# A change to a kernel

A Trainium2 kernel in raw Bass. Each change is traced through the code before it is run; then its result is given, and at the end why.

## The inputs

From the reference program:

~~~python
kernel_name = 'mk_prb_d4_jaxref_r8_e15e8f'
~~~

The reference program's inputs, by name, type and shape:

~~~text
L0_attn_x: float32 [4, 1024, 128]
L0_attn_ln_w: float32 [128]
L0_attn_ln_b: float32 [128]
L0_attn_f_inW: float32 [512, 128]
L0_attn_f_convW: float32 [256, 1, 4]
L0_attn_f_convb: float32 [256]
L0_attn_f_xprojW: float32 [40, 256]
L0_attn_f_dtW: float32 [256, 8]
L0_attn_f_dtb: float32 [256]
L0_attn_f_A_log: float32 [256, 16]
L0_attn_f_Dskip: float32 [256]
L0_attn_f_outW: float32 [128, 256]
L0_attn_b_inW: float32 [512, 128]
L0_attn_b_convW: float32 [256, 1, 4]
L0_attn_b_convb: float32 [256]
L0_attn_b_xprojW: float32 [40, 256]
L0_attn_b_dtW: float32 [256, 8]
L0_attn_b_dtb: float32 [256]
L0_attn_b_A_log: float32 [256, 16]
L0_attn_b_Dskip: float32 [256]
L0_attn_b_outW: float32 [128, 256]
L0_attn_proj_W: float32 [128, 256]
L0_attn_proj_b: float32 [128]
L0_ffn_gate_w: float32 [8, 128]
L0_ffn_gate_b: float32 [8]
L0_ffn_expert_w: float32 [8, 128, 128]
L0_ffn_expert_b: float32 [8, 128]
L1_attn_w_q: float32 [128]
L1_attn_w_k: float32 [128]
L1_attn_w_v: float32 [128]
L1_attn_w_o: float32 [128]
L1_ffn_w1: float32 [8, 512, 128]
L1_ffn_b1: float32 [8, 512]
L1_ffn_w2: float32 [8, 128, 512]
L1_ffn_b2: float32 [8, 128]
L2_attn_W_in: float32 [812, 128]
L2_attn_W_out: float32 [128, 256]
L2_attn_dt_bias: float32 [4]
L2_attn_B_bias: float32 [4, 128]
L2_attn_C_bias: float32 [4, 128]
L2_attn_B_norm_w: float32 [128]
L2_attn_C_norm_w: float32 [128]
L2_attn_D_param: float32 [4]
L2_ffn_weight: float32 [128, 128]
L2_ffn_alpha: float32 [1]
L2_ffn_bias: float32 [128]
L3_attn_W_qkv: float32 [128, 384]
L3_attn_b_qkv: float32 [384]
L3_attn_W_out: float32 [128, 128]
L3_attn_b_out: float32 [128]
L3_ffn_router_w: float32 [8, 128]
L3_ffn_w1: float32 [8, 512, 128]
L3_ffn_b1: float32 [8, 512]
L3_ffn_w2: float32 [8, 128, 512]
L3_ffn_b2: float32 [8, 128]
~~~

## The kernel

This version passes the check below. Parts that the changes do not touch are left out, as marked.

~~~python
import itertools
from contextlib import ExitStack
import numpy as np
import concourse.bass as bass
from concourse import mybir
from concourse.alu_op_type import AluOpType as ALU
ACT = mybir.ActivationFunctionType
F32 = mybir.dt.float32
BF16 = mybir.dt.bfloat16
AX_X = mybir.AxisListType.X
ds = bass.ds
P = 128
B, S, D = 4, 1024, 128
# ... lines 14 to 58 left out
    def done(self, ins, name):
        self.emitted.append(name)
        assert self.order[:len(self.emitted)] == self.emitted, (name, self.order[len(self.emitted) - 1])
        ins.then_inc(self.sem, 1)
    def close(self):
        assert self.emitted == self.order, self.order[len(self.emitted):]
class Kit:
# ... lines 66 to 68 left out
        self.nc, self.ctx, self.ins, self.out = nc, ctx, ins, out
# ... lines 70 to 72 left out
    def sem(self, name):
        return self.ctx.enter_context(self.nc.semaphore(name))
    def sb(self, name, shape, dt=F32, ctx=None):
        return (ctx or self.ctx).enter_context(self.nc.sbuf_tensor(name, shape, dt))
def when(eng, steps, name, *rounds):
    eng.wait_ge(steps.sem, steps.at(name, *rounds))
def hold(k, eng):
    eng.sem_inc(k.held, 1)
class Stream:
    def __init__(self, k, name, names, lead=2):
        self.names, self.lead = names, lead
        self.sem, self.next = k.sem(name), 0
    def seed(self, eng):
        eng.sem_inc(self.sem, self.lead * len(self.names))
    def at(self, name, n):
        return n * len(self.names) + (self.lead * len(self.names) + self.names.index(name) + 1)
    def done(self, ins, name):
        assert self.names[self.next] == name, (self.names[self.next], name)
        self.next = (self.next + 1) % len(self.names)
        ins.then_inc(self.sem, 1)
SMALL = 12
def load_stage(k):
    nc, ins = k.nc, k.ins
    k.x_tm = k.sb("x_tm", [P, NT, D])
# ... lines 97 to 99 left out
    k.ones = k.sb("ones", [P, P])
# ... lines 101 to 104 left out
    with nc.Block() as block:
        @block.sync
        def _(sp):
            x = ins["x"].rearrange("b (j p) d -> p (b j) d", p=P)
            for g, loaded in enumerate(k.s_x):
                sp.dma_start(k.x_tm[:, g * 4:g * 4 + 4, :], x[:, g * 4:g * 4 + 4, :]).then_inc(loaded, 16)
# ... lines 111 to 131 left out
def norm_stage(k, tag, src, keep=None, loads=None):
    nc = k.nc
    with ExitStack() as ctx:
        stats = k.sb(f"{tag}_stats", [P, NT, 6], ctx=ctx)
        tmp = k.sb(f"{tag}_tmp", [P, 6, NT], ctx=ctx)
        xn = k.sb(f"{tag}_xn", [P, 2, 4, D], ctx=ctx)
# ... lines 138 to 221 left out
    def done(self, ins, name, i):
        self.count += 1
        assert self.count == self.at(name, i), (name, i)
        ins.then_inc(self.sem, 1)
def mamba_weights(k, ctx, E):
    ins = k.ins
    sb = lambda x, shape, dt=F32: k.sb("m_" + x, shape, dt, ctx=ctx)
    W = {"inz": sb("inw_z", [P, 2, DI]), "wk": E["wk"],
# ... lines 230 to 241 left out
        E[name] = flat3(W["hC"][:, 1])[:, at:at + size]
# ... lines 243 to 264 left out
    nc, ins = k.nc, k.ins
    with ExitStack() as ctx:
        sb = lambda x, shape, dt=F32: k.sb("f0_" + x, shape, dt, ctx=ctx)
# ... lines 268 to 422 left out
def mamba_stage(k, pad, W, E):
    nc, ins = k.nc, k.ins
    with ExitStack() as ctx:
        sb = lambda x, shape, dt=F32: k.sb("m_" + x, shape, dt, ctx=ctx)
# ... lines 427 to 476 left out
        with nc.Block() as block:
            @block.sync
            def _(sp):
# ... lines 480 to 483 left out
                for n in range(NST):
# ... lines 485 to 489 left out
                    sp.dma_start(rowB[:, n % 4, :], bc[i, s, chunk(i, x)].partition_broadcast(P)).then_inc(s_B[n % 4], 16)
# ... lines 491 to 495 left out
                    sp.dma_start(rowC[:, n % 4, :], bc[i, NS + s, chunk(i, x)].partition_broadcast(P)).then_inc(s_C[n % 4], 16)
# ... lines 497 to 610 left out
            def _(act):
                act.activation(An[:], An[:], ACT.Exp).then_inc(setup_act, 1)
                act.wait_ge(setup_pe, 1)
                act.copy(wc[:].rearrange("p d c n -> p (d c n)"), ps[:, bankP, :]).then_inc(setup_act, 1)
                def inputs(i, c):
                    d = ITEMS[i][0]
                    for t in range(NT_S):
# ... lines 618 to 621 left out
                        A_PREP.done(act.activation(u[:, i % 2, c, t * CH:t * CH + CH], ps[:, bankP + 1 - t, :], ACT.Silu,
                                                   bias=col[:, d, 0, c:c + 1]), f"u{c}{t}", i)
# ... lines 624 to 630 left out
                def step_parts(i, c):
                    d = ITEMS[i][0]
                    for t in range(NT_S):
# ... lines 634 to 640 left out
                        A_PREP.done(act.activation(delta[:, i % 2, c, cols], ps[:, bankP + 1 - t, :], ACT.Relu,
                                                   bias=col[:, d, 1, c:c + 1]), f"relu{c}{t}", i)
                        A_PREP.done(act.activation(soft[:, c, cols], ps[:, bankP + 1 - t, :], ACT.Abs,
                                                   bias=col[:, d, 1, c:c + 1]), f"abs{c}{t}", i)
# ... lines 645 to 715 left out
            def _(pool):
# ... lines 717 to 723 left out
                def product(n):
# ... lines 725 to 730 left out
                    pool.tensor_tensor(dBx[:, n % NBUF], du[:, i % 2, :, chunk(i, x)],
                                       rowB[:, n % 4, :].unsqueeze(1).to_broadcast([P, HALF, CH]), ALU.mult).then_inc(dbx, 1)
# ... lines 733 to 755 left out
            def _(dve):
# ... lines 757 to 802 left out
                def weigh(n):
# ... lines 804 to 807 left out
                    dve.tensor_tensor(hC[:, n % NBUF], h[:, n % NBUF],
                                      ps[:, bankC, :].unsqueeze(1).to_broadcast([P, HALF, CH]), ALU.mult).then_inc(hc_dve, 1)
# ... lines 810 to 849 left out
def moe0_weights(k, ctx):
    ins = k.ins
    sb = lambda x, shape, dt=F32: k.sb("e0_" + x, shape, dt, ctx=ctx)
    E = {"wk": sb("conv_w", [P, 2, CONV, DI]), "eb": sb("expert_b", [P, NE]), "projb": sb("proj_b", [P, 1]),
# ... lines 854 to 859 left out
def moe0_stage(k, E, loads):
    nc = k.nc
    with ExitStack() as ctx:
        sb = lambda x, shape, dt=F32: k.sb("e0_" + x, shape, dt, ctx=ctx)
# ... lines 864 to 885 left out
        with nc.Block() as block:
# ... lines 887 to 923 left out
            def _(dve):
# ... lines 925 to 937 left out
                def residual(i):
# ... lines 939 to 941 left out
                    for j in range(i * 4, i * 4 + 4):
                        bn = dve.bn_stats(stats[:, j, :], k.x_tm[:, j, :])
                    V.done(bn, f"bn{i}")
                def statistics(h):
# ... lines 946 to 949 left out
                    V.done(dve.tensor_tensor(tmp[:, 1, at], me, mo, ALU.subtract), f"diff{h}")
# ... lines 951 to 961 left out
                V.done(dve.tensor_tensor(col[:], E["eb"][:], scale[:], ALU.mult), "bias")
# ... lines 963 to 971 left out
                for g in range(HP2, parts):
                    when(dve, T, f"tr{g - 4}")
                    for t in range(4):
                        j = g * 4 + t
                        w = dve.tensor_scalar(rows[:, g % 4, t, :], k.x_tm[:, j, :], mean[:, j:j + 1], rstd[:, j:j + 1],
                                              ALU.subtract, ALU.mult)
                    V.done(w, f"w{g}")
            @block.scalar
            def _(act):
                def relu(i, e):
# ... lines 982 to 985 left out
                    A.done(act.activation(r[:, n % 4, :], k.ps[:, n % 4, :], ACT.Relu, scale=scale[:, e:e + 1],
                                          bias=col[:, e:e + 1]), f"relu{i}{e}")
                def deviation(h):
                    at = slice(h * half, h * half + half)
                    when(act, V, f"var{h}")
                    A.done(act.activation(tmp[:, 5, at], tmp[:, 4, at], ACT.Sqrt, bias=k.eps), f"std{h}")
# ... lines 992 to 994 left out
                when(act, V, "bias")
# ... lines 996 to 1006 left out
            def _(pool):
                when(pool, V, "rstd0")
                for g in range(HP2):
                    for t in range(4):
                        j = g * 4 + t
                        w = pool.tensor_scalar(rows[:, g % 4, t, :], k.x_tm[:, j, :], mean[:, j:j + 1], rstd[:, j:j + 1],
                                               ALU.subtract, ALU.mult)
# ... lines 1014 to 1016 left out
HEADS, HD = 16, D // 16
# ... lines 1018 to 1043 left out
def layer1_weights(k, ctx):
    ins = k.ins
    sb = lambda x, shape, dt=F32: k.sb("l1_" + x, shape, dt, ctx=ctx)
    W = {"w": sb("w", [P, 4]), "head": sb("head", [P, P]), "w1": sb("w1", [P, NE, DFF]),
         "w2": sb("w2", [P, NE, FT, D]), "b1": sb("b1", [P, NE, FT]), "b2": sb("b2", [P, NE, D])}
    W["small"], W["expert"] = k.sem("l1_small"), [k.sem(f"l1_expert{e}") for e in range(NE)]
    def loads(sp):
# ... lines 1051 to 1054 left out
        for e, loaded in enumerate(W["expert"]):
            sp.dma_start(W["w1"][:, e, :], ins["L1f_w1T"][:, e, :]).then_inc(loaded, 16)
            sp.dma_start(W["w2"][:, e], ins["L1f_w2T"][:, e]).then_inc(loaded, 16)
            if e == 1:
                sp.dma_start(W["b2"][:], ins["L1f_b2"].partition_broadcast(P)).then_inc(W["small"], 16)
        sp.wait_ge(W["small"], 64)
    return W, loads
def layer1_stage(k, W, loads):
    nc = k.nc
    with ExitStack() as ctx:
        sb = lambda x, shape, dt=F32: k.sb("l1_" + x, shape, dt, ctx=ctx)
# ... lines 1066 to 1083 left out
        V = Steps(k, "dve", ["diff", "ste", "qk", "head", *[f"p{q}" for q in range(ahead)]] + [
            name for q, (i, n, m) in enumerate(order) for name in
            [f"p{q + ahead}"] * (q + ahead < NPAIR) + [f"bias{q - 1}"] * (1 <= q <= NE)
# ... lines 1087 to 1093 left out
        done = lambda q: [f"sign%d%d" % completed(q)] if completed(q) else []
# ... lines 1095 to 1103 left out
        with nc.Block() as block:
            block.sync(loads)
            @block.vector
            def _(dve):
# ... lines 1108 to 1110 left out
                def deviations(i):
# ... lines 1112 to 1115 left out
                    V.done(dve.tensor_tensor(tmp[:, 1, at], me, mo, ALU.subtract), f"diff{i}")
# ... lines 1117 to 1133 left out
                def bias(e):
                    x = k.x_tm[:].rearrange("p (b e) d -> p b e d", b=B)[:, :, e, :]
                    V.done(dve.tensor_tensor(x, x, W["b2"][:, e:e + 1, :].to_broadcast([P, B, D]), ALU.add), f"bias{e}")
                def add(e):
                    when(dve, V, f"bias{e}")
                    when(dve, T, f"attended{e}0")
                    x = k.x_tm[:].rearrange("p (b e) d -> p b e d", b=B)[:, :, e, :]
# ... lines 1141 to 1143 left out
                    for b in range(B):
                        bn = dve.bn_stats(stats[:, e, b, :], k.x_tm[:, b * NE + e, :])
                    V.done(bn, f"bn{e}")
                def through(i, n):
                    a = acc[:, n, i, :]
                    when(dve, A, f"sign{i}{n}")
                    V.done(dve.tensor_tensor(a, a, o[:, i, n, :], ALU.subtract), f"f{i}{n}")
# ... lines 1151 to 1155 left out
                V.done(dve.tensor_tensor(sg[:], sg[:], W["w"][:], ALU.subtract), "diff")
# ... lines 1157 to 1165 left out
                for q, (i, n, m) in enumerate(order):
                    if q + ahead < NPAIR:
                        product(q + ahead)
                    if 1 <= q <= NE:
                        bias(q - 1)
# ... lines 1171 to 1197 left out
                for e in late:
                    when(dve, T, f"tr{e - 4}")
                    for b in range(B):
                        w = dve.tensor_scalar(rows[:, e % 4, b, :], k.x_tm[:, b * NE + e, :], mean[:, e, b:b + 1],
                                              rstd[:, e, b:b + 1], ALU.subtract, ALU.mult)
# ... lines 1203 to 1256 left out
            def _(act):
                def gelu(e, f):
# ... lines 1259 to 1261 left out
                    A.done(act.activation(h[:, e % NHID, f, :], k.ps[:, bank_h + f % 2, :], ACT.Gelu,
                                          bias=W["b1"][:, e, f:f + 1]), f"gelu{e}{f}")
# ... lines 1264 to 1273 left out
                def deviation(i):
                    at = slice(i * PER_HALF, i * PER_HALF + PER_HALF)
                    when(act, V, f"var{i}")
                    A.done(act.activation(tmp[:, 5, at], tmp[:, 4, at], ACT.Sqrt, bias=k.eps), f"std{i}")
# ... lines 1278 to 1282 left out
                for e in early:
                    for b in range(B):
                        w = act.activation(rows[:, e, b, :], k.x_tm[:, b * NE + e, :], ACT.Identity, scale=rstd[:, e, b:b + 1],
                                           bias=shift[:, e, b:b + 1])
# ... lines 1287 to 1293 left out
            def _(pool):
                for i in range(HALVES):
                    for n in range(B - 1):
                        a = acc[:, n, i, :]
                        when(pool, A, f"sign{i}{n}")
                        G.done(pool.tensor_tensor(a, a, o[:, i, n, :], ALU.subtract), f"f{i}{n}")
# ... lines 1300 to 1302 left out
                        G.done(pool.tensor_tensor(a, a, sg[:, 3:4].to_broadcast([P, CH]), ALU.mult), f"h{i}{n}")
# ... lines 1304 to 1307 left out
NANG = 32
Z0, X0, B0, SM0 = 0, DI2, 2 * DI2, 2 * DI2 + 2 * P
NSM = 3 * H2 + NANG
CPB = S // P
# ... lines 1312 to 1316 left out
def mamba3_gates_stage(k, L):
    nc = k.nc
    with ExitStack() as ctx:
        sb = lambda x, shape, dt=F32: k.sb("g2_" + x, shape, dt, ctx=ctx)
# ... lines 1321 to 1323 left out
        ang, turn = (sb(x, [P, CPB, B, H2 * NANG]) for x in ("ang", "turn"))
# ... lines 1325 to 1327 left out
        wt, nw, keep = L["ternary"], L["norm_w"], L["keep"]
        winT = L["winT"]
        groups, pairs = NT // 4, CPB // 2
# ... lines 1331 to 1336 left out
        T = Steps(k, "pe", ["wsum", *of("x")[:early], *(f"sm{n}" for n in range(4)), *of("x")[early:2 * early],
                            *(f"z{n}" for n in range(2 * NCH)), "cum", "end", "shift", *of("x")[2 * early:],
                            *(f"th{c}" for c in range(CPB))])
        V = Steps(k, "dve", ["delta", *of("ss", "rs", "bcn")[:3 * early], "pre", "preA", "relu", "nabs",
                             "pos", "neg", "tern", "weff", "winD", "sp", "u1", "u1b", "corr",
                             *(f"ang{c}" for c in range(CPB)),
# ... lines 1343 to 1345 left out
        G = Steps(k, "pool", ["qz", *of("bcw")[:early], *(f"run{c}" for c in range(2, CPB)), *of("bcw")[early:], "cend"])
# ... lines 1347 to 1353 left out
        with nc.Block() as block:
# ... lines 1355 to 1359 left out
            def _(pe):
# ... lines 1361 to 1371 left out
                T.done(pe.matmul(k.ps[:, 7, 0:1], k.ones[:], wsum[:, 0:1], start=True, stop=True), "wsum")
# ... lines 1373 to 1393 left out
                T.done(pe.matmul(k.ps[:, 5, 0:NT * H2], k.ones[:], flat(L["adt"][:]), start=True, stop=True), "end")
# ... lines 1395 to 1401 left out
                for c in range(CPB):
# ... lines 1403 to 1411 left out
                    if c == 1:
                        mm = pe.matmul(o, k.ones[:], ang[:, 0], start=False, stop=True)
                    if c >= 2:
                        when(pe, G, f"run{c}")
                        mm = pe.matmul(o, k.ones[:], turn[:, c], start=False, stop=True)
                    T.done(mm, f"th{c}")
            @block.scalar
            def _(act):
# ... lines 1420 to 1424 left out
                def deviation(u):
                    when(act, V, f"ss{u}")
                    A.done(act.activation(ssq[:, u * 8:u * 8 + 8], ssq[:, u * 8:u * 8 + 8], ACT.Sqrt, scale=1.0 / P,
                                          bias=k.eps), f"std{u}")
                A.done(act.activation(neg[:], wt[:], ACT.Abs, accum_out=wsum[:, 0:1]), "wabs")
# ... lines 1430 to 1437 left out
                A.done(act.activation(t2[:], t2[:], ACT.Exp), "exp")
                when(act, A, "exp")
                A.done(act.activation(t3[:], t2[:], ACT.Ln, bias=k.one), "ln")
                A.done(act.activation(lam[:], sm[:, :, 2 * H2:3 * H2], ACT.Exp, scale=-1.0), "etrap")
# ... lines 1442 to 1448 left out
                A.done(act.activation(L["cend"][:], small(k.ps[:, 5, 0:NT * H2]), ACT.Exp), "eend")
                when(act, V, "wb")
                A.done(act.activation(L["wb"][:], L["wb"][:], ACT.Exp), "ewb")
# ... lines 1452 to 1455 left out
                for n in range(pairs):
# ... lines 1457 to 1461 left out
                    A.done(act.activation(at(L["cos"]), turn[:, 2 * n:2 * n + 2], ACT.Sin, scale=-1.0, bias=k.halfpi),
                           f"cos{n}")
            @block.vector
            def _(dve):
# ... lines 1466 to 1468 left out
                def normalize(u):
# ... lines 1470 to 1474 left out
                    V.done(dve.tensor_tensor(eight(flat(L["bc"][:, u * 4:u * 4 + 4, :])), eight(half(u)),
                                             ssq[:, u * 8:u * 8 + 8].unsqueeze(2).to_broadcast([P, 8, P]), ALU.mult),
# ... lines 1477 to 1482 left out
                step(dve.tensor_tensor(pre[:, 0], sm[:, :, 0:H2], L["dt_bias"][:].unsqueeze(1).to_broadcast([P, NT, H2]),
# ... lines 1484 to 1488 left out
                step(dve.tensor_scalar(neg[:], wt[:], -1.0, wsum[:, 1:2], ALU.mult, ALU.is_gt), "pos")
                step(dve.tensor_scalar(wt[:], wt[:], wsum[:, 1:2], None, ALU.is_gt), "neg")
                step(dve.tensor_tensor(wt[:], wt[:], neg[:], ALU.subtract), "tern")
                step(dve.tensor_scalar(L["weff"][:], wt[:], L["alpha"][:], None, ALU.mult), "weff")
                step(dve.tensor_tensor(L["winD"][:], winT[:, X0:B0].rearrange("p (h n) -> p h n", h=H2),
                                       L["D"][:].unsqueeze(2).to_broadcast([P, H2, HP]), ALU.mult), "winD")
# ... lines 1495 to 1497 left out
                step(dve.scalar_tensor_tensor(out=flat(t3[:]), in0=flat(t3[:]), scalar=-1.0, in1=flat(t2[:]),
                                              op0=ALU.add, op1=ALU.subtract), "u1b")
                step(dve.tensor_tensor(t1[:], t1[:], t3[:], ALU.subtract), "corr")
                dt = t1[:, 0]
                for c in range(CPB):
                    pick = lambda x: x.rearrange("p (b c) n -> p b c n", b=B)[:, :, c]
                    V.done(dve.tensor_tensor(ang[:, c].rearrange("p b (h a) -> p b h a", h=H2),
                                             pick(sm[:, :, 3 * H2:]).unsqueeze(2).to_broadcast([P, B, H2, NANG]),
                                             pick(dt).unsqueeze(3).to_broadcast([P, B, H2, NANG]), ALU.mult), f"ang{c}")
# ... lines 1507 to 1521 left out
                step(dve.tensor_tensor(L["wb"][:], small(k.ps[:, 5, 0:NT * H2]), L["cum"][:], ALU.subtract), "wb")
# ... lines 1523 to 1528 left out
                for n in range(pairs):
# ... lines 1530 to 1533 left out
                    if n == 0:
                        when(dve, G, f"run{CPB - 1}")
# ... lines 1536 to 1542 left out
            def _(pool):
                def weigh(u):
                    when(pool, V, f"bcn{u}")
                    part = L["bc"][:, u * 4:u * 4 + 4, :]
                    G.done(pool.tensor_tensor(part, part, flat(nw[:]).unsqueeze(1).to_broadcast([P, 4, 2 * P]), ALU.mult),
                           f"bcw{u}")
                G.done(pool.memset(q[:, NT:, :], 0.0), "qz")
                for u in range(early):
                    weigh(u)
                for c in range(2, CPB):
                    when(pool, V, f"ang{c - 1}")
                    if c > 2:
# ... lines 1555 to 1560 stand in the diff
                G.done(pool.tensor_tensor(L["cend"][:], L["cend"][:], keep[:], ALU.mult), "cend")
        for s in (A, T, V, G):
            s.close()
def mamba3_chunks_stage(k, L):
    nc = k.nc
    with ExitStack() as ctx:
        sb = lambda x, shape, dt=F32: k.sb("c2_" + x, shape, dt, ctx=ctx)
        xs, xns = sb("x", [P, 2, DI2]), sb("xn", [P, 2, P])
        ta = sb("triu_adt", [P, H2, P])
        bch = sb("bch", [P, 2, 2, H2, P])
        pa, pb, pc, pd = (sb(f"rope{i}", [P, 2, H2, NANG]) for i in range(4))
        wt = sb("wt", [P, 2, H2, P])
        bw = sb("bw", [P, 2, H2, P])
        bF, cF, cFe = sb("bF", [P, H2, P]), sb("cF", [P, H2, P]), sb("cFe", [P, 2, H2, P])
        ebc, arg, E = sb("ebc", [P, 2, H2, P]), sb("arg", [P, H2, P]), sb("E", [P, 2, H2, P])
# ... lines 1576 to 1583 stand in the diff
        BV = Stream(k, "b_dve", ["g", "H", "x"])
        BG = Stream(k, "b_pool", ["Ht"])
        zero = k.sem("s_H_zero")
        trB, trC, cum, st, yb, xb, outb, stateb = range(8)
        def pipeline(step, eng):
            step(0, None, None, 0)
            step(1, 0, None, 1)
            for n in range(2):
                step(n + 2, n + 1, n, n)
            with eng.Fori(1, NT // 2 - 1) as i:
                for u in range(2):
                    step(i * 2 + (u + 2), i * 2 + (u + 1), i * 2 + u, u)
            step(None, NT - 1, NT - 2, 0)
            step(None, None, NT - 1, 1)
        with nc.Block() as block:
            @block.vector
            def _(dve):
                for stream in (RV, SV, BV):
                    stream.seed(dve)
                dve.memset(H[:], 0.0).then_inc(zero, 1)
                def accept(c):
                    when(dve, BT, "out", c)
                    x = k.x_tm[:, ds(c, 1), :].rearrange("p a n -> p (a n)")
                    BV.done(dve.tensor_tensor(x, x, k.ps[:, outb, 0:D], ALU.add), "x")
                def rotate(c, u, done):
                    when(dve, ST, "trC", c - 2)
                    when(dve, SG, "bw", c - 2)
                    src = L["bc"][:, ds(c, 1), :].rearrange("p a (r n) -> p (a r) n", r=2)
                    RV.done(dve.tensor_tensor(bch[:, u], src.unsqueeze(2).to_broadcast([P, 2, H2, P]), L["hbias"][:],
                                              ALU.add), "bch")
                    when(dve, RV, "bch", c)
                    v1, v2 = bch[:, u, :, :, 0:NANG], bch[:, u, :, :, NANG:2 * NANG]
                    cos = L["cos"][:, ds(c, 1), :].rearrange("p a (h n) -> p a h n", h=H2).to_broadcast([P, 2, H2, NANG])
                    sin = L["sin"][:, ds(c, 1), :].rearrange("p a (h n) -> p a h n", h=H2).to_broadcast([P, 2, H2, NANG])
                    dve.tensor_tensor(pa[:], v1, cos, ALU.mult)
# ... lines 1619 to 1630 stand in the diff
                                                     op0=ALU.subtract, op1=ALU.add)
                    RV.done(a, "arg")
                def step(r, s, b, u):
                    done = None if b is None or isinstance(b, int) and b == 0 else b - 1
                    if r is not None:
                        rotate(r, u, done)
# ... lines 1637 to 1647 stand in the diff
                        BV.done(dve.tensor_tensor(g[:, u], y, L["zs"][:, :, ds(b * P, P)], ALU.mult), "g")
                        when(dve, BT, "state", b)
                        when(dve, BG, "Ht", b)
                        BV.done(dve.tensor_tensor(H[:], Ht[:], k.ps[:, stateb, 0:DI2].rearrange("p (h n) -> p h n", h=H2),
# ... lines 1652 to 1662 stand in the diff
            def _(pool):
                for stream in (RG, SG, BG):
                    stream.seed(pool)
                full = [P, H2, P]
                def step(r, s, b, u):
                    wide = lambda x, c: x[:, ds(c, 1), :].rearrange("p a h -> p (a h)").unsqueeze(2).to_broadcast(full)
                    if b is not None:
                        when(pool, BV, "H", b - 1)
                        hold(k, pool)
# ... lines 1672 to 1678 stand in the diff
                        cos = L["cos"][:, ds(r, 1), :].rearrange("p a (h n) -> p a h n", h=H2).to_broadcast([P, 2, H2, NANG])
# ... lines 1680 to 1686 stand in the diff
                        when(pool, RV, "n1", s)
                        when(pool, RG, "n2", s)
                        when(pool, BT, "state", s - 2)
                        hold(k, pool)
                        SG.done(pool.tensor_tensor(bw[:, 1 - u], bch[:, 1 - u, 0], wide(L["wb"], s), ALU.mult), "bw")
                pool.wait_ge(zero, 1)
                pipeline(step, pool)
            @block.scalar
            def _(act):
                for stream in (RA, SA):
                    stream.seed(act)
                def step(r, s, b, u):
                    if r is not None:
                        when(act, RT, "cum", r - 1)
                        for hd in range(H2):
                            t = act.activation(ta[:, hd, :], k.triu[:], ACT.Copy, scale=L["adt"][:, ds(r, 1), hd])
                        RA.done(t, "ta")
# ... lines 1704 to 1709 stand in the diff
                                               scale=L["v"][:, ds(s, 1), hd], bias=L["wdiag"][:, ds(s, 1), hd])
                        SA.done(t, "wt")
                    if r is not None:
                        when(act, RT, "cum", r)
                        when(act, SV, "cFe", r - 2)
                        RA.done(act.activation(flat(ebc[:, u]), k.ps[:, cum, :], ACT.Exp), "ebc")
                    if s is not None:
                        when(act, ST, "trB", s)
                        when(act, ST, "st", s - 1)
                        SA.done(act.copy(flat(bF[:]), k.ps[:, trB, :]), "bF")
                        when(act, ST, "trC", s)
# ... lines 1721 to 1730 stand in the diff
                for stream in (RT, ST, BT):
                    stream.seed(pe)
                def step(r, s, b, u):
                    if r is not None:
                        when(pe, RA, "ta", r)
                        when(pe, RV, "arg", r - 1)
                        RT.done(pe.matmul(k.ps[:, cum, :], k.ones[:], flat(ta[:]), start=True, stop=True), "cum")
                    if s is not None:
                        when(pe, SA, "xn", s)
                        when(pe, RV, "n1", s)
                        when(pe, RG, "n2", s)
                        ST.done(pe.matmul(k.ps[:, xb, 0:DI2], xns[:, 1 - u, :], L["winT"][:, X0:B0], start=True, stop=True),
                                "x")
                        for q, (bank, name) in enumerate(((trB, "trB"), (trC, "trC"))):
                            for hd in range(H2):
                                t = pe.transpose(k.ps[:, bank, hd * P:hd * P + P], bch[:, 1 - u, q, hd, :], k.ident[:])
                            ST.done(t, name)
                    if b is not None:
                        when(pe, SV, "M", b)
                        when(pe, SA, "x", b)
                        when(pe, BV, "H", b - 1)
                        for hd in range(H2):
                            o = k.ps[HP * (hd % 2):HP * (hd % 2) + HP, yb, (hd // 2) * P:(hd // 2) * P + P]
                            x = xs[:, u, hd * HP:hd * HP + HP]
                            if hd % 2 == 0:
# ... lines 1756 to 1761 stand in the diff
                        for hd in range(H2):
                            t = pe.matmul(k.ps[:, stateb, hd * HP:hd * HP + HP], bw[:, u, hd, :],
                                          xs[:, u, hd * HP:hd * HP + HP], start=True, stop=True)
                        BT.done(t, "state")
                    if s is not None:
                        when(pe, SA, "cF", s)
                        when(pe, SV, "Q", s - 1)
                        for hd in range(H2):
                            t = pe.matmul(k.ps[:, st, hd * P:hd * P + P], bF[:, hd, :], cF[:, hd, :], start=True, stop=True)
                        ST.done(t, "st")
# ... lines 1772 to 1779 stand in the diff
                        BT.done(t, "out")
                pe.wait_ge(zero, 1)
                pipeline(step, pe)
def layer2_weights(k, ctx):
# ... lines 1784 to 1790 stand in the diff
    def weights(sp):
        loads = [(L["winT"][:], ins["L2a_winT"]), (L["ternary"][:], ins["L2f_weightT"]),
                 (L["woutT"][:], ins["L2a_woutT"].rearrange("(c p) n -> p c n", p=P)),
                 (L["shift"][:], ins["shift"]), (L["corner"][:], ins["corner"]),
                 (L["maskneg"][:], ins["maskneg"]), (L["strict"][:], ins["strict"]),
                 (L["dt_bias"][:], ins["L2a_dt_bias"].partition_broadcast(P)),
                 (L["D"][:], ins["L2a_D_param"].partition_broadcast(P)),
                 (L["norm_w"][:], ins["L2a_norm_w"].partition_broadcast(P)),
# ... lines 1799 to 1805 stand in the diff
    return L, weights
def layer2(k, L):
    with ExitStack() as ctx:
        sb = lambda x, shape, dt=F32: k.sb("l2_" + x, shape, dt, ctx=ctx)
        L.update({x: sb(x, [P, NT, H2]) for x in ("adt", "cum", "wdiag", "v", "wb", "cend")})
        L.update(weff=sb("weff", [P, D]), winD=sb("winD", [P, H2, HP]), zs=sb("zs", [P, 2, TOK]), bc=sb("bc", [P, NT, 2 * P]),
                 sin=sb("sin", [P, NT, H2 * NANG]), cos=sb("cos", [P, NT, H2 * NANG]))
        mamba3_gates_stage(k, L)
        mamba3_chunks_stage(k, L)
GH = 4
NG = HEADS // GH
NI = B * NG
# ... lines 1818 to 1868 left out
def turned_out(s, g):
# ... lines 1870 to 1872 left out
    if bb is not None and g in (4, 5) and (bb, g) != (B - 1, 4):
        yield bb, g - 4
def projected_out(s, g):
# ... lines 1876 to 1878 left out
    if bb is not None and g in (8, 9) and (bb, g) != (B - 1, 8):
# ... lines 1880 to 1935 left out
def attn3_stage(k, R):
    nc, ins = k.nc, k.ins
    with ExitStack() as ctx:
        sb = lambda x, shape, dt=F32: k.sb("a3_" + x, shape, dt, ctx=ctx)
# ... lines 1940 to 1963 left out
        late = R["xn"][:, 0:2 * QT, :].rearrange("p t d -> p (t d)").rearrange("p (n s) -> p n s", n=2)
# ... lines 1965 to 1975 left out
        got = [x[:, n * 16:n * 16 + 16, :] for x in (R["xn"], free) for n in range(2)]
# ... lines 1977 to 2006 left out
        wide8 = lambda x: x.unsqueeze(2).to_broadcast([P, NT, NE])
# ... lines 2008 to 2025 left out
        with nc.Block() as block:
            @block.sync
            def _(sp):
                def store(b, first=0, landed=s_st):
                    for c, M in enumerate((AH, AM, AL)):
                        for n, x in enumerate("qk"):
                            sp.wait_ge(M.sem, M.at(x, b))
                            sp.dma_start(R["qk"][n, b * NG + first:b * NG + NG, c].rearrange("g d h s -> g (d h) s"),
                                         part_of[n][first * P // NG:, c, :]).then_inc(landed[n], 16)
                def store_first():
                    for c, M in enumerate((AH, AM, AL)):
                        for n, x in enumerate("qk"):
                            sp.wait_ge(M.sem, M.at(x, 0))
# ... lines 2039 to 2041 left out
                sp.dma_start(seg, ins["segments"].partition_broadcast(P)).then_inc(s_seg, 16)
# ... lines 2043 to 2046 left out
                for dst, src in ((bo[:], ins["L3a_bout"].partition_broadcast(P)), (wo[:], ins["L3a_wout"])):
                    sp.dma_start(dst, src).then_inc(s_o, 16)
                def stacks(c):
# ... lines 2050 to 2060 left out
                    for r in range(2):
                        for row, w in RUNS:
# ... lines 2063 to 2068 left out
                            sp.dma_start(ks[u][rows].rearrange("p h s -> p (h s)"),
                                         kk.unsqueeze(0).to_broadcast([w, HD, 2 * S])).then_inc(s_qk[u], 16)
# ... lines 2071 to 2078 left out
                def load_tile(kt):
# ... lines 2080 to 2089 left out
                    sp.dma_start(b2[:, u, :], ins["L3f_b2"][ds(e, 1), :].rearrange("a d -> (a d)").partition_broadcast(P))\
# ... lines 2091 to 2117 left out
                for n in range(B):
                    for u in range(2):
# ... lines 2120 to 2122 left out
                        sp.dma_start(out[:, n, 4 * u:4 * u + 4, :], k.x_tm[:, n * 8 + 4 * u:n * 8 + 4 * u + 4, :])\
# ... lines 2124 to 2134 left out
            def _(pe):
# ... lines 2136 to 2156 left out
                def count():
# ... lines 2158 to 2161 left out
                    pe.matmul(k.ps[:, bank + 1, :], k.ones[:], all_hot, start=True, stop=True).then_inc(s_done, 1)
# ... lines 2163 to 2214 left out
                def sums(c, g):
# ... lines 2216 to 2225 left out
                    for hd in range(GH):
                        mm = pe.matmul(k.ps[32 * hd:32 * hd + HD + 1, bankO, CH - w:CH], R["v"][:, c, kt, hd, :],
                                       pT[:, g % 3, hd, 0:w], start=kt == 0, stop=kt * P >= TILES[g][0] * CH,
# ... lines 2229 to 2275 left out
                def turn_normed(i):
# ... lines 2277 to 2280 left out
                    for t in range(4):
                        mm = pe.transpose(k.ps[:, tbank(n), t * P:t * P + P], R["xn"][:, 4 * i + t, :], k.ident[:])
# ... lines 2283 to 2343 left out
            def _(act):
                def project(b, part):
                    f = whole(b)
                    if part < 2:
                        n, x = part, "qk"[part]
                        for t in range(2):
# ... lines 2350 to 2355 left out
                            act.activation(f[:, n, t * CH:t * CH + CH], k.ps[:, tbank(u), :], ACT.Identity,
                                           bias=bcol[:, n:n + 1], scale=(float(HD) ** -0.5, 1.0)[n]).then_inc(t_read, 1)
# ... lines 2358 to 2376 left out
                def exps(c, g):
                    w = WIDTH[g]
                    for i, (r, es) in enumerate(TU[g]):
# ... lines 2380 to 2383 left out
                        hd = 2 * r + es[0]
                        dst = pT[:, g % 3, hd:hd + len(es), 0:w]
                        src = k.ps[:, tbank(n), 0:len(es) * w].rearrange("p (h q) -> p h q", q=w)
                        act.activation(dst, src, ACT.Exp).then_inc(t_read, 1)
                def gelu(kt, x):
# ... lines 2389 to 2392 left out
                    for f in range(HALF_F):
                        ff = x * HALF_F + f
                        a = act.activation(h[:, kt % 4, ff, :], k.ps[:, tbank(n), f * NSLOT:(f + 1) * NSLOT],
                                           ACT.Gelu_apprx_tanh, bias=b1[:, kt % 4, ff:ff + 1])
                    a.then_inc(t_read, 1)
                def deviation(n):
                    when(act, VN, f"var{n}")
                    tiles = slice(0, 8) if n == 0 else slice(8, NT)
                    act.activation(ntmp[:, 5, tiles], ntmp[:, 4, tiles], ACT.Sqrt, bias=k.eps).then_inc(deviations, 1)
                def normalize(i):
                    when(act, VN, "shift0")
                    for j in range(4 * i, 4 * i + 4):
                        a = act.activation(R["xn"][:, j, :], k.x_tm[:, j, :], ACT.Identity, scale=rstd[:, j:j + 1],
                                           bias=shift[:, j:j + 1])
# ... lines 2407 to 2428 left out
                act.activation(pr, pr, ACT.Exp).then_inc(router_exp, 1)
# ... lines 2430 to 2478 left out
                        one = dve.tensor_scalar(R["xn"][:, j, :], k.x_tm[:, j, :], rstd[:, j:j + 1], shift[:, j:j + 1],
                                                ALU.mult, ALU.add)
# ... lines 2481 to 2678 left out
            def _(pool):
# ... lines 2680 to 2687 left out
                for n in range(B):
                    x = k.x_tm[:, n * 8:n * 8 + 8, :]
                    pool.tensor_tensor(x, x, bo[:].unsqueeze(1).to_broadcast([P, 8, D]), ALU.add).then_inc(biased, 1)
# ... lines 2691 to 2718 left out
                def scatter(times):
                    for n in itertools.islice(scattering, times):
                        pool.indirect_dma_start(R["rows"], bass.IndirectOffsetOnAxis(ap=R["slot"][:, n:n + 1], axis=0),
                                                R["xn"][:, n % NT, :], None).then_inc(R["scattered"], 16)
# ... lines 2723 to 2751 left out
        sb = lambda x, shape, dt=F32: k.sb("l3_" + x, shape, dt, ctx=ctx)
# ... lines 2753 to 2759 left out
        ins, s_w = k.ins, k.sem("l3_weights")
# ... lines 2761 to 2768 left out
        R.update(loads=weights, loaded=s_w, n_loads=len(loads))
# ... lines 2770 to 2821 left out
        E, rest = moe0_weights(k, outer)
# ... lines 2823 to 2853 left out
    ins = {n: nc.dram_tensor(f"in_{n}", a.shape, mybir.dt.from_np(a.dtype), kind="ExternalInput").ap()
           for n, a in arrays.items()}
# ... lines 2856 to 2859 left out
~~~

## The check

Each version is built for the chip and then run in the instruction-level simulator with its race detector on. The run must end, and the outputs must be finite and agree with the reference within bounds. A version can fail by a data race, a semaphore race, a deadlock, NaN or inf, wrong values, a read of memory that it has not written, or a refusal by the build. The simulator fills memory that was never written with NaN and refuses most reads of bytes that still belong to an earlier tile.

## Change 1, to the kernel above

~~~diff
--- before.py
+++ after.py
@@ -1555,6 +1555,9 @@
                         when(pool, G, f"run{c - 1}")
                     G.done(pool.tensor_tensor(turn[:, c], ang[:, 0] if c == 2 else turn[:, c - 1],
                                               ang[:, c - 1], ALU.add), f"run{c}")
+                for n in range(B):
+                    x = k.x_tm[:, n * CPB:n * CPB + CPB, :]
+                    pool.tensor_tensor(x, x, L["bias"][:].unsqueeze(1).to_broadcast([P, CPB, D]), ALU.add)
                 for u in range(early, groups):
                     weigh(u)
                 when(pool, A, "eend")
@@ -1576,8 +1579,8 @@
         M = sb("M", [P, 2, H2, P])
         H, Ht = sb("H", [P, H2, HP]), sb("Ht", [P, H2, HP])
         g = sb("g", [P, 2, 2, P])
-        RV, SV = Stream(k, "rope_dve", ["bch", "ab", "n1", "arg"]), Stream(k, "score_dve", ["cFe", "Q", "M"])
-        RA, SA = Stream(k, "rope_act", ["ta", "ebc", "E"]), Stream(k, "score_act", ["xn", "wt", "bF", "cF", "x"])
+        RV, SV = Stream(k, "rope_dve", ["bch", "ab", "arg", "n1"]), Stream(k, "score_dve", ["Q", "M", "cFe"])
+        RA, SA = Stream(k, "rope_act", ["ta", "ebc"]), Stream(k, "score_act", ["xn", "E", "wt", "bF", "cF", "x"])
         RG, SG = Stream(k, "rope_pool", ["cd", "n2"]), Stream(k, "score_pool", ["bw"])
         RT, ST = Stream(k, "rope_pe", ["cum"]), Stream(k, "score_pe", ["x", "trB", "trC", "st"])
         BT = Stream(k, "b_pe", ["y", "state", "out"])
@@ -1619,12 +1622,14 @@
                     RV.done(dve.tensor_tensor(pb[:], v2, sin, ALU.mult), "ab")
                     if done is not None:
                         accept(done)
+                def first_half(c, u):
                     when(dve, RG, "cd", c)
                     when(dve, RV, "ab", c)
-                    RV.done(dve.tensor_tensor(v1, pa[:], pb[:], ALU.subtract), "n1")
+                    RV.done(dve.tensor_tensor(bch[:, u, :, :, 0:NANG], pa[:], pb[:], ALU.subtract), "n1")
                 def argument(c, u):
                     when(dve, RA, "ebc", c)
                     when(dve, RT, "cum", c)
+                    when(dve, SA, "E", c - 1)
                     for hd in range(H2):
                         a = dve.scalar_tensor_tensor(out=arg[:, hd, :], in0=k.ps[:, cum, hd * P:hd * P + P],
                                                      scalar=L["cum"][:, ds(c, 1), hd], in1=L["maskneg"][:],
@@ -1637,11 +1642,6 @@
                         argument(r, u)
                     elif done is not None:
                         accept(done)
-                    if s is not None:
-                        when(dve, SA, "cF", s)
-                        when(dve, RA, "ebc", s)
-                        when(dve, BT, "y", s - 2)
-                        SV.done(dve.tensor_tensor(cFe[:, 1 - u], cF[:], ebc[:, 1 - u], ALU.mult), "cFe")
                     if b is not None:
                         when(dve, BT, "y", b)
                         y = k.ps[:, yb, 0:2 * P].rearrange("p (a n) -> p a n", a=2)
@@ -1652,11 +1652,18 @@
                                                   ALU.add), "H")
                     if s is not None:
                         when(dve, ST, "st", s)
-                        when(dve, RA, "E", s)
+                        when(dve, SA, "E", s)
+                        when(dve, BT, "y", s - 2)
                         SV.done(dve.tensor_tensor(flat(M[:, 1 - u]), k.ps[:, st, :], flat(E[:, 1 - u]), ALU.mult), "Q")
+                    if r is not None:
+                        first_half(r, u)
+                    if s is not None:
                         when(dve, SV, "Q", s)
                         when(dve, SA, "wt", s)
                         SV.done(dve.tensor_tensor(M[:, 1 - u], M[:, 1 - u], wt[:, 1 - u], ALU.mult), "M")
+                        when(dve, SA, "cF", s)
+                        when(dve, RA, "ebc", s)
+                        SV.done(dve.tensor_tensor(cFe[:, 1 - u], cF[:], ebc[:, 1 - u], ALU.mult), "cFe")
                 pipeline(step, dve)
                 accept(NT - 1)
             @block.gpsimd
@@ -1672,7 +1679,7 @@
                         ce = L["cend"][:, ds(b, 1), :].rearrange("p a h -> p (a h)").unsqueeze(2).to_broadcast([P, H2, HP])
                         BG.done(pool.tensor_tensor(Ht[:], H[:], ce, ALU.mult), "Ht")
                     if r is not None:
-                        when(pool, RV, "bch", r)
+                        when(pool, RV, "ab", r)
                         when(pool, RG, "n2", r - 1)
                         hold(k, pool)
                         v1, v2 = bch[:, u, :, :, 0:NANG], bch[:, u, :, :, NANG:2 * NANG]
@@ -1680,7 +1687,6 @@
                         sin = L["sin"][:, ds(r, 1), :].rearrange("p a (h n) -> p a h n", h=H2).to_broadcast([P, 2, H2, NANG])
                         pool.tensor_tensor(pc[:], v1, sin, ALU.mult)
                         RG.done(pool.tensor_tensor(pd[:], v2, cos, ALU.mult), "cd")
-                        when(pool, RV, "ab", r)
                         when(pool, RG, "cd", r)
                         RG.done(pool.tensor_tensor(v2, pc[:], pd[:], ALU.add), "n2")
                     if s is not None:
@@ -1704,6 +1710,9 @@
                     if s is not None:
                         when(act, BT, "out", s - 2)
                         SA.done(act.copy(xns[:, 1 - u, :], k.xnT[:, ds(s * P, P)]), "xn")
+                        when(act, RV, "arg", s)
+                        when(act, SV, "Q", s - 2)
+                        SA.done(act.activation(E[:, 1 - u], arg[:], ACT.Exp), "E")
                         when(act, SV, "M", s - 2)
                         for hd in range(H2):
                             t = act.activation(wt[:, 1 - u, hd, :], L["strict"][:], ACT.Identity,
@@ -1721,10 +1730,6 @@
                         when(act, SV, "cFe", s - 1)
                         SA.done(act.copy(flat(cF[:]), k.ps[:, trC, :]), "cF")
                         SA.done(act.copy(xs[:, 1 - u, :], k.ps[:, xb, 0:DI2]), "x")
-                    if r is not None:
-                        when(act, RV, "arg", r)
-                        when(act, SV, "Q", r - 2)
-                        RA.done(act.activation(E[:, u], arg[:], ACT.Exp), "E")
                 pipeline(step, act)
             @block.tensor
             def _(pe):
@@ -1756,6 +1761,8 @@
                                 pe.matmul(k.ps[:, yb, hd // 2 * P:hd // 2 * P + P], flat(L["winD"][:, hd:hd + 2, :]),
                                           xns[:, u, :], start=True, stop=False, skip_group_check=True)
                             pe.matmul(o, x, M[:, u, hd, :], start=False, stop=False, skip_group_check=True)
+                            if hd == 0:
+                                when(pe, SV, "cFe", b)
                             t = pe.matmul(o, H[:, hd, :], cFe[:, u, hd, :], start=False, stop=True, skip_group_check=True)
                         BT.done(t, "y")
                         when(pe, SG, "bw", b)
@@ -1772,8 +1779,7 @@
                     if b is not None:
                         o = k.ps[:, outb, 0:D]
                         when(pe, BV, "x", b - 1)
-                        pe.matmul(o, k.ones[0:1, :], L["bias"][:], start=True, stop=False)
-                        pe.matmul(o, xns[:, u, :], L["weff"][:], start=False, stop=False)
+                        pe.matmul(o, xns[:, u, :], L["weff"][:], start=True, stop=False)
                         when(pe, BV, "g", b)
                         for q in range(2):
                             t = pe.matmul(o, g[:, u, q, :], L["woutT"][:, q, :], start=False, stop=q == 1)
@@ -1784,7 +1790,7 @@
     ins, s_w = k.ins, k.sem("s_g2_weights")
     sb = lambda x, shape, dt=F32: k.sb("l2_" + x, shape, dt, ctx=ctx)
     L = {"winT": sb("winT", [P, SM0 + NSM]), "woutT": sb("woutT", [P, 2, D]), "hbias": sb("hbias", [P, 2, H2, P]),
-         "bias": sb("bias", [1, D]), "maskneg": sb("maskneg", [P, P]), "strict": sb("strict", [P, P]),
+         "bias": sb("bias", [P, D]), "maskneg": sb("maskneg", [P, P]), "strict": sb("strict", [P, P]),
          "ternary": sb("ternary", [P, P]), "shift": sb("shift", [P, P]), "corner": sb("corner", [P, P]),
          "dt_bias": sb("dt_bias", [P, H2]), "D": sb("D", [P, H2]), "norm_w": sb("norm_w", [P, 2, P]),
          "keep": sb("keep", [P, NT, H2]), "alpha": sb("alpha", [P, 1])}
@@ -1799,7 +1805,7 @@
                  (L["hbias"][:], ins["L2a_head_bias"].partition_broadcast(P)),
                  (L["keep"][:], ins["keep"].partition_broadcast(P)),
                  (L["alpha"][:], ins["L2f_alpha"].partition_broadcast(P)),
-                 (L["bias"][:], ins["L2f_bias"].rearrange("(a n) -> a n", a=1))]
+                 (L["bias"][:], ins["L2f_bias"].partition_broadcast(P))]
         for dst, src in loads:
             sp.dma_start(dst, src).then_inc(s_w, 16)
         sp.wait_ge(s_w, 16 * len(loads))
~~~

### Trace

1. The hunks, in the diff's order.
   - Gates, Pool: four unsignalled `tensor_tensor` adds of `L["bias"]` onto `k.x_tm[:, n * CPB:n * CPB + CPB, :]`.
   - Chunks, streams: RV becomes bch, ab, arg, n1. SV becomes Q, M, cFe. RA loses E; SA becomes xn, E, wt, bF, cF, x.
   - DVE: n1 moves into `first_half`; `argument` gains a wait for SA E(c-1); cFe moves after M; Q now waits SA E(s) and BT y(s-2).
   - Pool: the RV ab wait moves ahead of `pc` and `pd`.
   - ACT: E is now made for s, in buffer 1-u, before wt.
   - PE: a cFe wait before the first `H` matmul; the bias matmul into bank `outb` goes, and weff takes `start=True`.
   - Weights: `bias` goes from [1, D] to [P, D], loaded by `partition_broadcast`.

2. Do the builder's order assertions hold? Number a step k, with r=k, s=k-1, b=k-2. DVE emits bch and ab in `rotate`, x(k-3) in `accept`, arg, g(k-2), H(k-2), Q(k-1), n1(k), M(k-1), cFe(k-1). RV sees bch, ab, arg, n1; SV sees Q, M, cFe; BV sees x of the earlier chunk, then g, H. ACT emits ta; xn, E, wt; ebc; bF, cF, x. RA and SA match their lists. At k=NT (NT = B * CPB = 4 * 8 = 32) r is None and only the s and b parts run, in the same orders. The two bodies inside `Fori` each emit a whole round, so `self.next` wraps cleanly.

3. Do the seeds cover the first rounds? SA has 6 names and seed 12. `when(dve, SA, "E", c - 1)` at c=0 asks -6+12+2 = 8, which passes. At c=1 it asks 14, which is E(0). `when(act, SV, "Q", s - 2)` at s=0 asks -6+6+1 = 1 against seed 6; at s=2 it asks 7, Q(0). `when(dve, BT, "y", s - 2)` at s=0 asks 1 against 6. Each stream is still incremented by one engine, including E, which stays on ACT.

4. Is `arg`, a single buffer, safe now that E is a step later? ACT in step k waits `when(act, RV, "arg", s)`, arg(k-1), and reads it. DVE in step k writes arg(k) only after SA E(k-1). ACT reaches E(k-1) before ebc(k), which DVE also awaits, and E(k-1) needs only arg(k-1) and Q(k-3) from DVE, both issued in earlier DVE steps. So the buffer is ordered and the new wait makes no cycle.

5. Buffer parity: steps 0, 1, 2, 3 have u=0, 1, 0, 1, so 1-u = s mod 2. E(s) is written to E[:, 1-u] after Q(s-2), the last reader of that half. Q(s) reads the same half after SA E(s).

6. M and cFe lost their old position behind one y wait. Q(s) writes M[:, 1-u], whose old reader is PE's y(s-2). The line `when(dve, BT, "y", s - 2)` now stands before Q, and the M and cFe writes follow it on DVE. y is signalled by the last matmul of its round; the Trainium skill's page on TensorE says matmuls start and complete in program order, so that signal covers earlier reads of M and cFe.

7. Can PE read cFe too early? It waits M(b), which now comes before cFe(b). The first `H` matmul is preceded by `when(pe, SV, "cFe", b)` at hd=0, and hd=1 and later follow that wait on PE. The matmuls before it read winD, xns, xs and M only. Closed.

8. The rope halves. Pool waits ab(r), so bch and DVE's read of v2 into `pb` are finished; then it reads v1 and v2, signals cd, waits cd and writes v2. DVE's n1 writes v1 after cd(r), when Pool's `pc` has been read, and after its own ab, so `pa` and `pb` are complete. Next step's `pa` write follows `when(dve, RV, "bch", c)`, a count above the previous n1. The next overwrite of the same bch half waits trC(c-2) and bw(c-2). Both ordered.

9. The other single buffers. cF(k-1) is written after SV cFe(k-2), and bF's wait on st(k-2) precedes it, so both old readers are done. DVE reads cF and ebc after SA cF(s) and RA ebc(s). ebc(k) overwrites its half after cFe(k-2), issued at the end of DVE step k-1. wt(k-1) waits M(k-3). xn(k-1) waits out(k-3), which also covers xs.

10. PSUM. Bank cum: DVE reads after ebc(c), so ACT and DVE do not overlap there, and cum(k+1) waits arg(k). Bank st: st(k-1) waits Q(k-2). Bank yb: y(k-1) waits BV H(k-2), which is after g's read. Bank outb: weff with `start=True` still follows `when(pe, BV, "x", b - 1)`, and the two `g` matmuls accumulate over the same columns, so the group opens correctly without the bias matmul.

11. Is there a cycle? Middle trip k=6.
    - DVE: ebc(6) needs cum(6), which needs ta(6) and arg(5). ACT before it needs out(3), from PE step 5, and g(3) for that is from DVE step 5.
    - PE step 6 needs n1(5), n2(5), M(4), cFe(4), H(3) and bw(4); the DVE items all end in step 5 or earlier, and Pool's bw(4) is step 5.
    - st(5) needs cF(5), which needs trC(5) and cFe(4). Q(5) then runs.
    - n1(6) needs cd(6), whose Pool step needs H(3) and ab(6), both earlier on DVE. bw(5) needs n1(5).
    - The first trip, k=0, has DVE reach ab(0), Pool cd(0), ACT ta and ebc around PE cum(0), then arg(0), n1(0).
    - In the last trips, k=32 asks E(31) of arg(31), and k=33 needs M(31) and cFe(31) from DVE step 32.

    Nothing waits for something behind itself.

12. The new Pool adds. The operands are SBUF: x is [P, 8, 128] and the bias broadcasts from [P, D] to the same shape, fp32. Four ranges 0-7, 8-15, 16-23, 24-31 cover each of 32 tiles once, equal to one bias per old out. No G name is emitted, so G's order is intact. The neighbours touch `turn`, `ang` and `L["bc"]`, not `x_tm`.

13. Who wrote `L["bias"]`? The DMA in `weights`, counted in `16 * len(loads)` with the list length unchanged. `s_w` is neither in L nor returned, and SP waits it out itself. Gates already reads siblings such as `L["ternary"]` without it, consistent with a load in an earlier block; the call site is left out. The 1-D source broadcasts as `L2a_dt_bias` does. Per-partition size stays 512 bytes.

14. Could another engine touch `x_tm` in the gates block? No printed line there names it; left-out lines cannot be excluded. The next reader printed is `accept`, in the following Block, and `cend`, written by Pool at the gates' end and read next stage with no semaphore between, relies on the same boundary.

15. Weighing. No fault was found in the streams, buffers, banks or step graph. The riskiest new access is the unsignalled Pool write of `x_tm`, closed by the end of the gates Block before `accept`; the next is the early PE start on M, closed by `when(pe, SV, "cFe", b)`. The sum is the same apart from rounding order. The forecast is a pass.

Verdict before the run: it passes the check (chance of passing: 88 in 100).

### Result

The version passed the check. It also gave the right result on a Trainium2 chip.

## Why change 1 passed

A near version failed with a data race:

~~~text
RaceCondition: Single-core race (core 0)
READ(c2_cFe) without proper synchronization with prior op WRITE(c2_cFe) which is DVE instruction #1287, but this READ is only synchronized with DVE instructions through #1286.
Prior Instruction I-11230 : DVE TensorTensor wait:S[rope_act]>=6 out=[dt.float32@c2_cFe_set:[[1024, 128], [1, 512]]] in=[dt.float32@c2_cF_set:[[512, 128], [1, 512]], dt.float32@c2_ebc_set:[[1024, 128], [1, 512]]] op=AluOpType.mult  update:S[score_dve]++1
[cut]
~~~

From that version to this one:

~~~diff
--- before.py
+++ after.py
@@ -1762,4 +1762,6 @@
                                           xns[:, u, :], start=True, stop=False, skip_group_check=True)
                             pe.matmul(o, x, M[:, u, hd, :], start=False, stop=False, skip_group_check=True)
+                            if hd == 0:
+                                when(pe, SV, "cFe", b)
                             t = pe.matmul(o, H[:, hd, :], cFe[:, u, hd, :], start=False, stop=True, skip_group_check=True)
                         BT.done(t, "y")
~~~

The easiest place to break is PE's read of `cFe`. Before the change DVE signalled cFe, Q, M in that order, so PE's `when(pe, SV, "M", b)` covered cFe as well. The new list is `["Q", "M", "cFe"]`: M's count is now one lower than cFe's, and a wait for M says nothing about cFe of the same chunk.

The line that restores the order is `when(pe, SV, "cFe", b)` at `hd == 0`, placed before the first matmul that takes `cFe[:, u, hd, :]`; the matmuls for later heads follow it on PE. The matmuls ahead of it read winD, xns, xs and M, so of the `score_dve` signals the one for M is enough there.

The near version differs from this one only by those two lines. Its message says the read of `c2_cFe` is synchronized with DVE through #1286 while the write is DVE instruction #1287. That write is a `TensorTensor` mult of `c2_cF` and `c2_ebc` that increments `score_dve`, which is the moved cFe product. DVE issues M just before it, so #1286 is likely M. The rule that a wait for a count below the write's own does not cover the read comes from the message and the code.

The opposite hazard, overwriting cFe too early, is closed by `when(dve, BT, "y", s - 2)`, which now stands before Q.

The trace in hindsight. The forecast was right. Step 7 decided it: it found that M(b) now precedes cFe(b) and closed the read with the added wait, which the near version's race confirms. Step 15 ranked this second, behind the Pool write of `x_tm`.

Step 8 is false in the words "when Pool's `pc` has been read": cd(r) means that Pool has read v1 into `pc`, and `pc` itself is read later, by n2; the order claimed for v1 stands. Step 11's list for PE step 6 is incomplete: out(4) also needs x(3) and g(4), both from DVE step 6. That makes no cycle, because x(3) needs out(3) from PE step 5, g(4) needs y(4), and out(4) is the last item of PE step 6.

Steps 13 and 14 rested on left-out lines: where the bias load is called and whether other gates code touches `x_tm`. The pass answers both for the simulator, and the chip run gave the right result too.

To carry over. When signals on one counted semaphore are reordered, recheck each consumer that waited on a later name to cover an earlier one: here PE's wait for M stopped covering cFe once cFe was signalled after it.
